# A change to a kernel

A Trainium2 kernel in raw Bass. Each change is traced through the code before it is run; then its result is given, and at the end why.

## The inputs

The reference program's inputs, by name, type and shape:

~~~text
x: float32 [2, 2048, 512]
cond_8: float32 [2, 8]
L0_cond_weight: float32 [8, 512, 512]
L0_cond_mask: float32 [512, 512]
L0_cond_bias: float32 [512]
L0_ffn_w_gate: float32 [2048, 512]
L0_ffn_w_up: float32 [2048, 512]
L0_ffn_w_down: float32 [512, 2048]
~~~

## The kernel

This version passes the check below. Parts that the changes do not touch are left out, as marked.

~~~python
from contextlib import ExitStack
import concourse.bass as bass
from concourse import mybir
F32 = mybir.dt.float32
BF16 = mybir.dt.bfloat16
F16 = mybir.dt.float16
ALU = mybir.AluOpType
ACT = mybir.ActivationFunctionType
AX = mybir.AxisListType
P = 128
BATCH, SEQ, HID, INNER, G = 2, 2048, 512, 2048, 8
TILES = BATCH * SEQ // P
HALF = TILES // BATCH
KH = HID // P
CH = INNER // 512
KI = INNER // P
PIECES = 4
T16 = P // G
BLOCKS = P // T16
EARLY = 6
FIRST = 3
XSLOTS = 8
LATE = TILES - 2
HSLOTS = 3
QSLOTS = 4
PLAIN = 8
SEEDED = 8
PAIR0 = SEEDED // 2
PAIR_END = LATE // 2
COND_C = 6
SUM_BANK = (7, 7, 7)
ROUND = 12582912.0
QMAX = 127.0
FLOOR = 1e-5
GATE, UP, MIX = 4, 0, 6
GA, GB, LAST = (4, 6, 0), (5, 7, 3), (6, 7, UP)
DOWN, UDOWN = 2, 3
PLAIN_BANK = GB[0], DOWN, LAST[0]
GFIRST = 3
GROUPS = HALF - GFIRST
GSTEP = 2 * GFIRST
USTEP = 10
UFIRST = (USTEP - GSTEP) // 2
LATE_SLICES = {(0, 1): (0, 0), (0, 2): (0, 1), (0, 3): (0, 2), (1, 0): (0, 3), (1, 1): (1, 0), (1, 2): (1, 1),
               (1, 3): (1, 2), (2, 0): (1, 3)}
PAIRS = HALF - 2
NB = HID // 2
def cond_bank(t):
    return t % 8 if t < PLAIN or t >= LATE else 2 * ((t // 2 - 7) % 3) + t % 2
def tiles_read(t):
    return t + 1 if t < PLAIN else PLAIN + t - LATE + 1
def apart(j):
    return isinstance(j, int) and j < UDOWN
def down_places(j):
    if apart(j):
        return (DOWN, slice(0, HID // 2)), (DOWN + 1, slice(0, HID // 2))
    return (DOWN, slice(0, HID // 2)), (DOWN, slice(HID // 2, HID))
def pair_banks(r):
    return cond_bank(2 * r), cond_bank(2 * r + 1)
KB = KI // 2
QBUF = 4
LOOP = range(3, 7)
def build(nc, xT, x, y_col, wcond, mask, bias, w_gate, w_up, w_down, out):
    with ExitStack() as ctx:
        def sb(name, shape, dt):
            return ctx.enter_context(nc.sbuf_tensor(name, shape, dt))
        def sem(name):
            return ctx.enter_context(nc.semaphore(name))
        tern_gate = sb("tern_gate", [P, CH, KH, 512], F16)
        tern_up = sb("tern_up", [P, CH, KH, 512], F16)
        tern_down = sb("tern_down", [P, KI, HID], F16)
        mask_sb = tern_down[:, :, :].rearrange("p a n -> p (a n)").bitcast(F32).rearrange("p (b k n) -> p b k n", b=BATCH, k=KH)
        w_bot = sb("w_bot", [P, BATCH, KH, HID], F32)
        qT = sb("qT", [P, TILES, KH, P], F16)
        xT_sb = sb("xT_sb", [P, XSLOTS, KH, P], F32)
        wc = sb("wc", [P, KH, BLOCKS, HID], F32)
        raw_a = wc[:, 0:2].rearrange("p k g n -> p (k g n)").rearrange("p (a n) -> p a n", a=PIECES)
        raw_b = wc[:, 2:4].rearrange("p k g n -> p (k g n)").rearrange("p (a n) -> p a n", a=PIECES)
        low = wc[:, 0:2].rearrange("p k g n -> p (k g n)")
        combo = low[:, 0:4096].bitcast(F16).rearrange("p (i k n) -> p i k n", i=4, k=KB)
        q2T = low[:, 4096:8192].bitcast(F16).rearrange("p (b k n) -> p b k n", b=QBUF, k=KI)
        area = wc[:, 2:4].rearrange("p k g n -> p (k g n)")
        prod = area[:, 0:4096].rearrange("p (b n) -> p b n", b=2)
        qsum = area[:, 4096:6144].bitcast(F16).rearrange("p (i k n) -> p i k n", i=4, k=KB)
        q2 = area[:, 6144:7168].bitcast(F16)
        silu = area[:, 7168:8192].rearrange("p (b n) -> p b n", b=2)
        post = w_bot[:, :].rearrange("p b k n -> p (b k n)")
        shared = post[:, 0:NB]
        gshared = post[:, 512:1536].rearrange("p (q n) -> p q n", q=2)
        gc22 = post[:, 1536:2560].rearrange("p (q n) -> p q n", q=2)
        gsum = post[:, 2560:3584].bitcast(F16).rearrange("p (b i k n) -> p b i k n", b=2, i=4, k=2)
        late = xT_sb[:, :].rearrange("p a k n -> p (a k n)")
        gsilu = late[:, 2048:4096].rearrange("p (q b n) -> p q b n", q=2, b=2)
        gcombo = [late[:, 0:2048].bitcast(F16).rearrange("p (i k n) -> p i k n", i=4, k=2), sb("gcombo", [P, 4, 2, 512], F16)]
        ucombo = ([area[:, 7168:8192].bitcast(F16).rearrange("p (i k n) -> p i k n", i=2, k=2)[:, i] for i in range(2)]
                  + [tern_gate[:, 2 + i, 0:2] for i in range(2)])
        ushared = post[:, 3584:4096]
        result = sb("result", [P, 2, HID], F32)
        bias_diff = sb("bias_diff", [P, NB], F32)
        x_res = sb("x_res", [P, 2, HID], F32)
        h_sb = sb("h_sb", [P, HSLOTS, HID], F32)
        q_sb = sb("q_sb", [P, QSLOTS, HID], F16)
        bias_sb = sb("bias_sb", [P, HID], F32)
        y_sb = sb("y_sb", [P, BATCH], F32)
        fold = sb("fold", [P, T16], F32)
        half_on = sb("half_on", [P, 2], F32)
        mix_w = sb("mix_w", [P, 3 * T16], F32)
        ident = sb("ident", [P, P], BF16)
        ones = sb("ones", [P, P], F32)
        abs_sum = sb("abs_sum", [P, 3, PIECES], F32)
        w_mean = sb("w_mean", [P, 4], F32)
        w_inv = sb("w_inv", [P, 4], F32)
        h_max = sb("h_max", [P, 8], F32)
        h_inv = sb("h_inv", [P, 8], F32)
        h_unit = sb("h_unit", [P, TILES], F32)
        gate_unit = sb("gate_unit", [P, TILES], F32)
        up_step = sb("up_step", [P, TILES], F32)
        out_unit = sb("out_unit", [P, TILES], F32)
        step_inv = sb("step_inv", [P, TILES], F32)
        p_floor = sb("p_floor", [P, TILES], F32)
        p_part = sb("p_part", [P, 2, 2], F32)
        p_max = sb("p_max", [P, 2], F32)
        p_inv = sb("p_inv", [P, 2], F32)
        p_scale = sb("p_scale", [P, 2], F32)
        warm = sb("warm", [P, 1], F32)
        cond_t0 = mask_sb[:, 0].rearrange("p k n -> p (k n)").rearrange("p (i k n) -> p i k n", i=4, k=2)
        shared0 = mask_sb[:, 1, 3].rearrange("p (b n) -> p b n", b=2)
        cond_t = gcombo[1].rearrange("p i k n -> p (i k n)").bitcast(F32).rearrange("p (i k n) -> p i k n", i=4, k=2)
        x_sum = [buf[:, :].rearrange("p b n -> p (b n)").rearrange("p (i k n) -> p i k n", i=4, k=2) for buf in (result, x_res)]
        cond_shared_sb = post[:, 0:512].rearrange("p (b n) -> p b n", b=2)
        x_tail = q_sb[:, :].rearrange("p a n -> p (a n)").bitcast(F32).rearrange("p (b n) -> p b n", b=2)
        ps = ctx.enter_context(nc.psum_tensor("ps", [P, 8, 512], F32))
        s_small = sem("s_small")
        s_bias = sem("s_bias")
        s_mask = [[sem(f"s_mask{b}_{k}") for k in range(KH)] for b in range(BATCH)]
        s_wc = [[sem(f"s_wc{k}_{i}") for i in range(4)] for k in range(KH)]
        s_raw = [[sem(f"s_raw{m}_{a}") for a in range(PIECES)] for m in range(3)]
        s_xT = [sem(f"s_xT{i}") for i in range(XSLOTS)]
        s_qT = [sem(f"s_qT{i}") for i in range(QSLOTS)]
        s_q2T = [sem(f"s_q2T{i}") for i in range(2)]
        s_xres = [sem(f"s_xres{i}") for i in range(2)]
        s_store = [sem(f"s_store{i}") for i in range(2)]
        ident_zero = sem("ident_zero")
        ident_ready = sem("ident_ready")
        fold_ready = sem("fold_ready")
        mix_w_ready = sem("mix_w_ready")
        half_ready = sem("half_ready")
        mix_psum = sem("mix_psum")
        half_copied = sem("half_copied")
        half_merged = sem("half_merged")
        w_bot0_ready = sem("w_bot0_ready")
        w_bot1_ready = sem("w_bot1_ready")
        abs_done = sem("abs_done")
        ones_ready = sem("ones_ready")
        abs_all_done = sem("abs_all_done")
        mean_step = sem("mean_step")
        scaled = sem("scaled")
        scaled_down = sem("scaled_down")
        clipped = sem("clipped")
        tern_done = sem("tern_done")
        cond_psum = sem("cond_psum")
        h_ready = sem("h_ready")
        h_col = sem("h_col")
        bias_diff_ready = sem("bias_diff_ready")
        cond_t_ready = [sem(f"cond_t_ready{b}") for b in range(BATCH)]
        x_sum_ready = sem("x_sum_ready")
        cond_seeded = sem("cond_seeded")
        cond_first = sem("cond_first")
        cond_copied = sem("cond_copied")
        cond_shared = sem("cond_shared")
        cond_shared_out = sem("cond_shared_out")
        cond_u2 = sem("cond_u2")
        cond_summed = sem("cond_summed")
        cond_u3 = sem("cond_u3")
        cond_c22 = sem("cond_c22")
        h_rounded = sem("h_rounded")
        q_ready = sem("q_ready")
        units_ready = sem("units_ready")
        gate_psum = sem("gate_psum")
        up_psum = sem("up_psum")
        silu_ready = sem("silu_ready")
        prod_ready = sem("prod_ready")
        part_ready = sem("part_ready")
        p_col = sem("p_col")
        p_rounded = sem("p_rounded")
        combo_ready = sem("combo_ready")
        sum_ready = sem("sum_ready")
        even_rounded = sem("even_rounded")
        sum3_ready = sem("sum3_ready")
        sum2_ready = sem("sum2_ready")
        ucombo_ready = sem("ucombo_ready")
        up_half_psum = sem("up_half_psum")
        gcombo_ready = [sem(f"gcombo_ready{q}") for q in range(2)]
        gsum_ready = sem("gsum_ready")
        group_psum = [sem(f"group_psum{q}") for q in range(3)]
        gshared_copied = [sem(f"gshared_copied{q}") for q in range(3)]
        gseed_copied = [sem(f"gseed_copied{q}") for q in range(3)]
        gseed_summed = [sem(f"gseed_summed{q}") for q in range(3)]
        gc22_done = [sem(f"gc22_done{q}") for q in range(3)]
        gsilu_ready = [sem(f"gsilu_ready{q}") for q in range(2)]
        shared_copied = sem("shared_copied")
        seed_copied = sem("seed_copied")
        c11_out = sem("c11_out")
        c12_out = sem("c12_out")
        c21_out = sem("c21_out")
        seed_summed = sem("seed_summed")
        c22_done = sem("c22_done")
        c22_scaled = sem("c22_scaled")
        unit_done = sem("unit_done")
        s_xtail = sem("s_xtail")
        s_last = sem("s_last")
        q2_ready = [sem(f"q2_ready{i}") for i in range(2)]
        down_psum = sem("down_psum")
        result_ready = sem("result_ready")
        plain_psum = sem("plain_psum")
        plain_scaled = sem("plain_scaled")
        last_ready = sem("last_ready")
        last_rounded = sem("last_rounded")
        tail_rounded = sem("tail_rounded")
        raws = [raw_a, raw_b, raw_a]
        abs_out = [tern_gate[:, :].rearrange("p c k n -> p c (k n)").bitcast(BF16),
                   tern_up[:, :].rearrange("p c k n -> p c (k n)").bitcast(BF16),
                   tern_down[:, :].rearrange("p (a k) n -> p a (k n)", a=PIECES).bitcast(BF16)]
        terns = [tern_gate[:, :].rearrange("p c k n -> p c (k n)"), tern_up[:, :].rearrange("p c k n -> p c (k n)"),
                 tern_down[:, :].rearrange("p (a k) n -> p a (k n)", a=PIECES)]
        def pair_shared(r):
            return shared0[:, r % 2] if 2 * r < HALF else cond_shared_sb[:, r % 2]
        block = ctx.enter_context(nc.Block())
        @block.sync
        def _(sp):
            def load_xT(t):
                if t >= XSLOTS:
                    sp.wait_ge(cond_psum, t - XSLOTS + 1)
                sp.dma_start(xT_sb[:, t % XSLOTS], xT[t]).then_inc(s_xT[t % XSLOTS], 16)
            def load_mask(b, k):
                sp.dma_start(mask_sb[:, b, k], mask[b, :, k]).then_inc(s_mask[b][k], 16)
            def load_wc(k):
                for i in range(4 if k > 0 else 0):
                    sp.dma_start(wc[:, k, 2 * i:2 * i + 2], wcond[k, :, 2 * i:2 * i + 2]).then_inc(s_wc[k][i], 16)
                load_mask(0, k)
            def load_raw(m, src, a):
                sp.dma_start(raws[m][:, a], src[a]).then_inc(s_raw[m][a], 16)
            def transpose_q(t):
                sp.wait_ge(q_ready, t + 1)
                sp.dma_start_transpose(qT[:, t], q_sb[:, t % QSLOTS]).then_inc(s_qT[t % QSLOTS], 16)
# ... lines 246 to 302 left out
            def transpose_q2(t):
                if t >= QBUF:
                    sp.wait_ge(down_psum, 7 * ((t - QBUF) // 2 + 1))
                for half in range(2):
                    sp.wait_ge(q2_ready[half], t + 1)
                    sp.dma_start_transpose(q2T[:, t % QBUF, KB * half:KB * half + KB, :],
                                           q2[:, 1024 * half:1024 * half + 1024]).then_inc(s_q2T[half], 16)
            def store(t):
                par = t % 2
                sp.wait_ge(result_ready, t + 1)
                sp.dma_start(out[t], result[:, par]).then_inc(s_store[par], 16)
                if t + 2 < LATE:
                    sp.dma_start(x_res[:, par], x[t + 2]).then_inc(s_xres[par], 16)
            for s in range(1, TILES):
                if s % 2 == 1 and s >= 5:
                    store(s - 5)
                    if s >= USTEP - 1:
                        transpose_q2(s - 1)
                    store(s - 4)
                if s % 2 == 0 or s < USTEP - 1:
                    transpose_q2(s - 1)
                if s in (2, 3):
# ... lines 325 to 327 left out
                        sp.wait_ge(s_qT[q], 16 * (TILES // QSLOTS))
                    for i in range(2):
                        sp.dma_start(x_tail[:, i], x[LATE + i]).then_inc(s_xtail, 16)
            transpose_q2(TILES - 1)
            store(LATE - 2)
            sp.wait_ge(last_ready, 1)
            sp.dma_start(out[LATE], h_sb[:, 0]).then_inc(s_last, 16)
            for half in range(2):
                cut = slice(NB * half, NB * half + NB)
                sp.wait_ge(last_ready, 2 + half)
                sp.dma_start(out[LATE + 1][:, cut], h_sb[:, 1, cut]).then_inc(s_last, 16)
            for par in range(2):
                sp.wait_ge(s_store[par], 16 * (LATE // 2))
            sp.wait_ge(s_last, 48)
        @block.gpsimd
        def _(pool):
            nc.gpsimd.memset(ident[:, :], 0.0).then_inc(ident_zero, 1)
            pool.wait_ge(ident_zero, 1)
            nc.gpsimd.affine_select(out=ident[:, :], in_=ident[:, :], compare_op=ALU.not_equal, fill=1.0, base=0,
                                    pattern=[[-1, P]], channel_multiplier=1).then_inc(ident_ready, 1)
            nc.gpsimd.memset(ones[:, :], 1.0).then_inc(ones_ready, 1)
            def combine_gate(q):
                combos, done = gcombo[q], gcombo_ready[q]
                pool.wait_ge(tern_done, PIECES)
                pool.wait_ge(cond_psum, LATE - 2 if q == 0 else LATE)
                for k in range(2):
                    b11, b12 = tern_gate[:, q, k], tern_gate[:, q + 2, k]
                    b21, b22 = tern_gate[:, q, 2 + k], tern_gate[:, q + 2, 2 + k]
                    nc.gpsimd.tensor_tensor(combos[:, 0, k], b12, b11, ALU.subtract).then_inc(done, 1)
                    nc.gpsimd.tensor_tensor(combos[:, 2, k], b22, b12, ALU.subtract).then_inc(done, 1)
                    pool.wait_ge(done, 4 * k + 1)
                    nc.gpsimd.tensor_tensor(combos[:, 1, k], b22, combos[:, 0, k], ALU.subtract).then_inc(done, 1)
                    pool.wait_ge(done, 4 * k + 3)
                    nc.gpsimd.tensor_tensor(combos[:, 3, k], b21, combos[:, 1, k], ALU.subtract).then_inc(done, 1)
            def combine_cond(b):
                b11, b12 = w_bot[:, b, 0:2, 0:NB], w_bot[:, b, 0:2, NB:HID]
                b21, b22 = w_bot[:, b, 2:4, 0:NB], w_bot[:, b, 2:4, NB:HID]
                combos, done = (cond_t0, cond_t)[b], cond_t_ready[b]
                pool.wait_ge((w_bot0_ready, w_bot1_ready)[b], KH)
                nc.gpsimd.tensor_tensor(combos[:, 0], b12, b11, ALU.subtract).then_inc(done, 1)
                nc.gpsimd.tensor_tensor(combos[:, 2], b22, b12, ALU.subtract).then_inc(done, 1)
                pool.wait_ge(done, 1)
                nc.gpsimd.tensor_tensor(combos[:, 1], b22, combos[:, 0], ALU.subtract).then_inc(done, 1)
                pool.wait_ge(done, 3)
                nc.gpsimd.tensor_tensor(combos[:, 3], b21, combos[:, 1], ALU.subtract).then_inc(done, 1)
            def apply_mask(k):
                pool.wait_ge(half_merged, 2 * k + 2)
                pool.wait_ge(s_mask[1][k], 16)
                nc.gpsimd.tensor_tensor(w_bot[:, 1, k], w_bot[:, 1, k], mask_sb[:, 1, k], ALU.mult).then_inc(w_bot1_ready, 1)
            def scale_piece(m, a):
                pool.wait_ge(mean_step, 3 * (m + 1))
                nc.gpsimd.tensor_scalar(raws[m][:, a], raws[m][:, a], w_inv[:, m:m + 1], ROUND, ALU.mult, ALU.add
                                        ).then_inc(scaled, 1)
            def pair_sum(r, i):
                s0, s1, n, sums = 2 * r % XSLOTS, 2 * r % XSLOTS + 1, r - PAIR0, x_sum[r % 2]
                a11, a12, a21, a22 = xT_sb[:, s0, 0:2], xT_sb[:, s0, 2:4], xT_sb[:, s1, 0:2], xT_sb[:, s1, 2:4]
                if i == 0:
                    for slot in (s0, s1):
                        pool.wait_ge(s_xT[slot], 16 * (2 * r // XSLOTS + 1))
                if n >= 2:
                    freed, count = ((cond_shared, n - 1), (cond_u2, n - 1), (cond_u3, n - 1), (cond_psum, 2 * r - 2))[i]
                    pool.wait_ge(freed, count)
                if i in (1, 3):
                    pool.wait_ge(x_sum_ready, 4 * n + (0, 1, 0, 2)[i])
                in0, in1, op = ((a21, a22, ALU.add), (sums[:, 0], a11, ALU.subtract), (a11, a21, ALU.subtract),
                                (a12, sums[:, 1], ALU.subtract))[i]
                nc.gpsimd.tensor_tensor(sums[:, i], in0, in1, op).then_inc(x_sum_ready, 1)
            def first_sums(r):
                pair_sum(r, 0)
                pair_sum(r, 1)
            def last_sums(r):
                pair_sum(r, 2)
                pair_sum(r, 3)
            combine_cond(0)
            for k in range(KH):
                apply_mask(k)
            first_sums(4)
            last_sums(4)
            first_sums(5)
            last_sums(5)
            combine_cond(1)
            first_sums(6)
            for a in range(PIECES):
                scale_piece(0, a)
                last_sums(6 + a)
                first_sums(7 + a)
            for a in range(PIECES):
                scale_piece(1, a)
                last_sums(10 + a)
                first_sums(11 + a)
            last_sums(14)
            b11, b12 = tern_down[:, 0:KB, 0:NB], tern_down[:, 0:KB, NB:HID]
            b21, b22 = tern_down[:, KB:KI, 0:NB], tern_down[:, KB:KI, NB:HID]
            pool.wait_ge(tern_done, 3 * PIECES)
            nc.gpsimd.tensor_tensor(combo[:, 0], b12, b11, ALU.subtract).then_inc(combo_ready, 1)
            nc.gpsimd.tensor_tensor(combo[:, 2], b22, b12, ALU.subtract).then_inc(combo_ready, 1)
            pool.wait_ge(combo_ready, 1)
            nc.gpsimd.tensor_tensor(combo[:, 1], b22, combo[:, 0], ALU.subtract).then_inc(combo_ready, 1)
            pool.wait_ge(combo_ready, 3)
            nc.gpsimd.tensor_tensor(combo[:, 3], b21, combo[:, 1], ALU.subtract).then_inc(combo_ready, 1)
            def unit_of(t):
                pool.wait_ge(p_col, 3 * t + 1)
                nc.gpsimd.tensor_scalar(out_unit[:, t:t + 1], p_max[:, t % 2:t % 2 + 1], up_step[:, t:t + 1], w_mean[:, 2:3],
                                        ALU.mult, ALU.mult).then_inc(unit_done, 1)
            def finish_first(j):
                pool.wait_ge(c11_out, j + 1)
                pool.wait_ge(c12_out, j + 1)
                pool.wait_ge(s_xres[0], 16 * j + 16)
                nc.gpsimd.tensor_tensor(result[:, 0], result[:, 0], x_res[:, 0], ALU.add).then_inc(result_ready, 1)
            def scale_c22(j):
                pool.wait_ge(c22_done, j + 1)
                nc.gpsimd.tensor_scalar(result[:, 1, NB:HID], result[:, 1, NB:HID], out_unit[:, 2 * j + 1:2 * j + 2], 1.0,
                                        ALU.mult, ALU.mult).then_inc(c22_scaled, 1)
            def finish_second(j):
                pool.wait_ge(c21_out, j + 1)
                pool.wait_ge(c22_scaled, j + 1)
                pool.wait_ge(s_xres[1], 16 * j + 16)
                nc.gpsimd.tensor_tensor(result[:, 1], result[:, 1], x_res[:, 1], ALU.add).then_inc(result_ready, 1)
            def finish_plain(i):
                pool.wait_ge(plain_scaled, i + 1)
                pool.wait_ge(s_xres[i], 16 * PAIRS + 16)
                nc.gpsimd.tensor_tensor(result[:, i], result[:, i], x_res[:, i], ALU.add).then_inc(result_ready, 1)
            def add_tiles(g, i):
                t0, t1, b = GSTEP + 2 * g, GSTEP + 2 * g + 1, g % 2
                a11, a12, a21, a22 = qT[:, t0, 0:2], qT[:, t0, 2:4], qT[:, t1, 0:2], qT[:, t1, 2:4]
                if i == 0:
                    if g == 0:
                        pool.wait_ge(cond_psum, TILES)
                        for q in range(QSLOTS):
                            pool.wait_ge(s_qT[q], 16 * ((LATE - 1 - q) // QSLOTS + 1))
                    if g == GROUPS - 1:
                        for q in range(QSLOTS):
                            pool.wait_ge(s_qT[q], 16 * (TILES // QSLOTS))
                    if g >= 2:
                        for q in range(2):
                            pool.wait_ge(group_psum[q], 7 * g - 7)
                    if g >= UFIRST + 2:
                        pool.wait_ge(group_psum[2], 7 * (g - UFIRST) - 7)
                if i in (1, 3):
                    pool.wait_ge(gsum_ready, 4 * g + (0, 1, 0, 2)[i])
                in0, in1, op = ((a21, a22, ALU.add), (gsum[:, b, 0], a11, ALU.subtract), (a11, a21, ALU.subtract),
                                (a12, gsum[:, b, 1], ALU.subtract))[i]
                nc.gpsimd.tensor_tensor(gsum[:, b, i], in0, in1, op).then_inc(gsum_ready, 1)
            def combine_up(k):
                b11, b12, b21, b22 = tern_up[:, 0, k], tern_up[:, 2, k], tern_up[:, 0, 2 + k], tern_up[:, 2, 2 + k]
                if k == 0:
                    pool.wait_ge(prod_ready, 4 * GSTEP)
                    pool.wait_ge(gate_psum, 4 * GSTEP)
                nc.gpsimd.tensor_tensor(ucombo[0][:, k], b12, b11, ALU.subtract).then_inc(ucombo_ready, 1)
                nc.gpsimd.tensor_tensor(ucombo[2][:, k], b22, b12, ALU.subtract).then_inc(ucombo_ready, 1)
                pool.wait_ge(ucombo_ready, 4 * k + 1)
                nc.gpsimd.tensor_tensor(ucombo[1][:, k], b22, ucombo[0][:, k], ALU.subtract).then_inc(ucombo_ready, 1)
                pool.wait_ge(ucombo_ready, 4 * k + 3)
                nc.gpsimd.tensor_tensor(ucombo[3][:, k], b21, ucombo[1][:, k], ALU.subtract).then_inc(ucombo_ready, 1)
            def third_sum(j):
                b0 = 2 * j % QBUF
                pool.wait_ge(sum_ready, 2 * j + 2)
                pool.wait_ge(down_psum, 7 * j - 2)
                nc.gpsimd.tensor_tensor(qsum[:, 3], q2T[:, b0, KB:KI], qsum[:, 1], ALU.subtract).then_inc(sum3_ready, 1)
            def second_sum(j):
                b0 = 2 * j % QBUF
                pool.wait_ge(down_psum, 7 * j - 1)
                nc.gpsimd.tensor_tensor(qsum[:, 2], q2T[:, b0, 0:KB], q2T[:, b0 + 1, 0:KB], ALU.subtract).then_inc(sum2_ready, 1)
            def round_half(t, half):
                pool.wait_ge(p_col, 3 * t + 3)
                cut = prod[:, 0, 1024 * half:1024 * half + 1024]
                nc.gpsimd.tensor_scalar(cut, cut, p_scale[:, 0:1], ROUND, ALU.mult, ALU.add).then_inc(even_rounded, 1)
            def convert_half(t, half):
                if t == LATE and half == 1:
                    pool.wait_ge(tail_rounded, 1)
                else:
                    pool.wait_ge(even_rounded, t - USTEP + 3 + half)
                pool.wait_ge(s_q2T[half], 16 * t)
                cut = slice(1024 * half, 1024 * half + 1024)
                nc.gpsimd.tensor_scalar(q2[:, cut], prod[:, 0, cut], -ROUND, 1.0, ALU.add, ALU.mult).then_inc(q2_ready[half], 1)
            for t in range(USTEP - 1):
                if t % 2 == 0:
                    if GSTEP - 2 <= t:
                        add_tiles((t - GSTEP + 2) // 2, 0)
                        add_tiles((t - GSTEP + 2) // 2, 1)
                    if t >= 4:
                        finish_first((t - 4) // 2)
                else:
                    if t >= 5:
                        scale_c22((t - 5) // 2)
                    if GSTEP - 1 <= t:
                        add_tiles((t - GSTEP + 1) // 2, 3)
                        add_tiles((t - GSTEP + 1) // 2, 2)
                    if t >= 5:
                        finish_second((t - 5) // 2)
                if t in (GSTEP, GSTEP + 1):
                    combine_up(t - GSTEP)
                unit_of(t)
                if t == 1:
                    combine_gate(1)
                if t == 2:
                    combine_gate(0)
            for t in range(USTEP - 1, TILES - 1, 2):
                for half in range(2):
                    round_half(t - 1, half)
                    convert_half(t - 1, half)
                scale_c22((t - 5) // 2)
                add_tiles((t - GSTEP + 1) // 2, 3)
                add_tiles((t - GSTEP + 1) // 2, 2)
                third_sum((t - 3) // 2)
                finish_second((t - 5) // 2)
                unit_of(t)
                second_sum((t - 3) // 2)
                if t + 1 < TILES - 2:
                    add_tiles((t - GSTEP + 3) // 2, 0)
                    add_tiles((t - GSTEP + 3) // 2, 1)
                finish_first((t - 3) // 2)
                if t + 1 < LATE:
                    unit_of(t + 1)
            round_half(LATE, 0)
            for half in range(2):
                convert_half(LATE, half)
            scale_c22(PAIRS - 1)
            finish_second(PAIRS - 1)
            unit_of(LATE)
            unit_of(TILES - 1)
            finish_plain(0)
            finish_plain(1)
        @block.scalar
        def _(act):
            def abs_sum_piece(m, a):
                act.wait_ge(s_raw[m][a], 16)
                if m == 2 and a == 0:
                    act.wait_ge(w_bot1_ready, KH)
                    act.wait_ge(cond_psum, HALF)
                nc.scalar.activation(abs_out[m][:, a], raws[m][:, a], ACT.Abs, accum_out=abs_sum[:, m, a:a + 1]
                                     ).then_inc(abs_done, 1)
            def cond_convert(t):
                slot, q = t % HSLOTS, t % QSLOTS
                if t >= QSLOTS:
                    act.wait_ge(s_qT[q], 16 * (t // QSLOTS))
                nc.scalar.activation(q_sb[:, q], h_sb[:, slot], ACT.Copy, bias=-ROUND).then_inc(q_ready, 1)
            def cond_round(t):
                slot = t % HSLOTS
                act.wait_ge(h_col, 3 * t + 3)
                nc.scalar.activation(h_sb[:, slot], h_sb[:, slot], ACT.Copy, bias=ROUND, scale=h_inv[:, slot:slot + 1]
                                     ).then_inc(h_rounded, 1)
                act.wait_ge(h_rounded, t + 1)
                cond_convert(t)
            def seed_bias(r):
                if r < PAIR0 + 3:
                    act.wait_ge(h_ready, 2 * r - 6)
                else:
                    act.wait_ge(h_rounded, 2 * r - 5)
                act.wait_ge(s_bias, 16)
                nc.scalar.activation(ps[:, pair_banks(r)[1], 0:NB], bias_sb[:, 0:NB], ACT.Copy).then_inc(cond_seeded, 1)
            def copy_first(r):
                b0, b1 = pair_banks(r)
                act.wait_ge(cond_first, r - PAIR0 + 1)
                if r >= PAIR0 + 3:
                    act.wait_ge(h_rounded, 2 * r - 4)
                nc.scalar.activation(ps[:, b0, 0:NB], ps[:, b1, 0:NB], ACT.Copy).then_inc(cond_copied, 1)
            def scale_down(a):
                act.wait_ge(mean_step, 9)
                nc.scalar.activation(raws[2][:, a], raws[2][:, a], ACT.Copy, bias=ROUND, scale=w_inv[:, 2:3]).then_inc(scaled_down, 1)
            def pair_round(r, i):
                t, c = 2 * r + i, 4 + 2 * (r % 2) + i
                act.wait_ge(h_col, 6 * r + 6)
                act.wait_ge(q_ready, t - HSLOTS + 1)
                nc.scalar.activation(h_sb[:, t % HSLOTS], ps[:, pair_banks(r)[i]], ACT.Copy, bias=ROUND, scale=h_inv[:, c:c + 1]
                                     ).then_inc(h_rounded, 1)
            def pair_convert(r):
                act.wait_ge(h_rounded, 2 * r + 2)
                cond_convert(2 * r)
                cond_convert(2 * r + 1)
            def unit_column(s):
                return gate_unit[:, s:s + 1]
            def silu_chunk(s, i):
                n = 4 * s + i
                act.wait_ge(gate_psum, n + 1)
                if s == 0 and i == 0:
                    act.wait_ge(units_ready, 4)
                if n >= 2:
                    act.wait_ge(prod_ready, n - 1)
                bank = (GATE, GATE + 1)[i % 2] if s < GSTEP - 1 else GB[i % 2]
                nc.scalar.activation(silu[:, n % 2], ps[:, bank], ACT.Silu, scale=unit_column(s)).then_inc(silu_ready, 1)
            def copy_gshared(g, q):
                act.wait_ge(group_psum[q], 7 * g + 1)
                if g > 0:
                    act.wait_ge(gc22_done[q], g)
                nc.scalar.activation(gshared[:, q], ps[:, GA[q]], ACT.Copy).then_inc(gshared_copied[q], 1)
            def copy_ushared(n):
                act.wait_ge(group_psum[2], 7 * n + 1)
                if n > 0:
                    act.wait_ge(gc22_done[2], n)
                nc.scalar.activation(ushared, ps[:, GA[2]], ACT.Copy).then_inc(gshared_copied[2], 1)
            def copy_useed(n):
                act.wait_ge(group_psum[2], 7 * n + 2)
                act.wait_ge(prod_ready, 4 * (USTEP + 2 * n - 1) + 3)
                nc.scalar.activation(ps[:, GB[2]], ps[:, GA[2]], ACT.Copy).then_inc(gseed_copied[2], 1)
            def copy_gseed(g, q):
                act.wait_ge(group_psum[q], 7 * g + 2)
                if g == 0:
                    act.wait_ge(silu_ready, 4 * GSTEP)
                nc.scalar.activation(ps[:, GB[q]], ps[:, GA[q]], ACT.Copy).then_inc(gseed_copied[q], 1)
            def silu_block(g, q, i):
                s = GSTEP + 2 * g
                if s + i // 2 == HALF:
                    act.wait_ge(units_ready, 8)
                if i < 3:
                    act.wait_ge(group_psum[q], 7 * g + (3, 6, 7)[i])
                else:
                    act.wait_ge(gc22_done[q], g + 1)
                if g > 0 or i >= 2:
                    act.wait_ge(prod_ready, 4 * s + q + (-3, -1, 1, 3)[i])
                source = (ps[:, GB[q]], ps[:, GB[q]], ps[:, GA[q]], gc22[:, q])[i]
                nc.scalar.activation(gsilu[:, q, i % 2], source, ACT.Silu, scale=unit_column(s + i // 2)
                                     ).then_inc(gsilu_ready[q], 1)
            def round_tile(t, par):
                act.wait_ge(p_col, 3 * t + 3)
                nc.scalar.activation(prod[:, par], prod[:, par], ACT.Copy, bias=ROUND, scale=p_scale[:, par:par + 1]
                                     ).then_inc(p_rounded, 1)
            def round_second_half(t):
                act.wait_ge(p_col, 3 * t + 3)
                cut = prod[:, 0, 1024:2048]
                nc.scalar.activation(cut, cut, ACT.Copy, bias=ROUND, scale=p_scale[:, 0:1]).then_inc(tail_rounded, 1)
            def convert(t, par, half):
                if t < TILES - 1:
                    act.wait_ge(p_rounded, t + 1 if t < USTEP - 2 else USTEP - 2 + (t - USTEP + 3) // 2)
                else:
                    act.wait_ge(last_rounded, half + 1)
                if t > 0:
                    act.wait_ge(s_q2T[half], 16 * t)
                nc.scalar.activation(q2[:, 1024 * half:1024 * half + 1024], prod[:, par, 1024 * half:1024 * half + 1024],
                                     ACT.Copy, bias=-ROUND).then_inc(q2_ready[half], 1)
            def copy_shared(j):
                act.wait_ge(down_psum, 7 * j + 1)
                if j > 0:
                    act.wait_ge(c22_done, j)
                bank, cut = down_places(j)[1]
                nc.scalar.activation(shared, ps[:, bank, cut], ACT.Copy).then_inc(shared_copied, 1)
            def copy_seed(j):
                act.wait_ge(down_psum, 7 * j + 2)
                act.wait_ge(shared_copied, j + 1)
                (abank, acut), (bank, cut) = down_places(j)
                nc.scalar.activation(ps[:, bank, cut], ps[:, abank, acut], ACT.Copy).then_inc(seed_copied, 1)
            def scale_c11(j):
                act.wait_ge(down_psum, 7 * j + (3 if apart(j) else 4))
                act.wait_ge(unit_done, 2 * j + 1)
                if j > 0:
                    act.wait_ge(s_store[0], 16 * j)
                bank, cut = down_places(j)[1]
                nc.scalar.activation(result[:, 0, 0:NB], ps[:, bank, cut], ACT.Copy, scale=out_unit[:, 2 * j:2 * j + 1]
                                     ).then_inc(c11_out, 1)
            def scale_c12(j):
                if apart(j):
                    act.wait_ge(down_psum, 7 * j + 5)
                else:
                    act.wait_ge(c22_done, j + 1)
                bank, cut = down_places(j)[1]
                nc.scalar.activation(result[:, 0, NB:HID], ps[:, bank, cut], ACT.Copy, scale=out_unit[:, 2 * j:2 * j + 1]
                                     ).then_inc(c12_out, 1)
            def scale_c21(j):
                act.wait_ge(down_psum, 7 * j + 7)
                act.wait_ge(unit_done, 2 * j + 2)
                if j > 0:
                    act.wait_ge(s_store[1], 16 * j)
                nc.scalar.activation(result[:, 1, 0:NB], ps[:, DOWN, 0:NB], ACT.Copy, scale=out_unit[:, 2 * j + 1:2 * j + 2]
                                     ).then_inc(c21_out, 1)
            def scale_plain(i):
                act.wait_ge(plain_psum, i + 1)
                act.wait_ge(unit_done, 2 * PAIRS + i + 1)
                act.wait_ge(s_store[i], 16 * PAIRS)
                nc.scalar.activation(result[:, i], ps[:, PLAIN_BANK[i]], ACT.Copy, scale=out_unit[:, 2 * PAIRS + i:2 * PAIRS + i + 1]
                                     ).then_inc(plain_scaled, 1)
            def odd_step(s):
                j = (s - 3) // 2 if s >= 3 else None
                g = (s - GSTEP) // 2 if s >= GSTEP else None
                nxt = (s + 1 - GSTEP) // 2 if GSTEP - 1 <= s < TILES - 1 else None
                if g is not None:
                    for i in (2, 3):
                        for q in range(2):
                            silu_block(g, q, i)
                else:
                    silu_chunk(s, 0)
                    silu_chunk(s, 1)
                if s >= 5:
# ... lines 710 to 783 left out
            def last_step():
                for q in range(2):
                    silu_block(GROUPS - 1, q, 2)
                silu_block(GROUPS - 1, 0, 3)
                scale_c21(PAIRS - 1)
                silu_block(GROUPS - 1, 1, 3)
                round_second_half(LATE)
            def even_half_step(s):
                j, g = (s - 4) // 2, (s - GSTEP) // 2
                for q in range(2):
                    silu_block(g, q, 0)
                round_tile(s - 1, 1)
                convert(s - 1, 1, 0)
                scale_c11(j)
                for q in range(2):
                    silu_block(g, q, 1)
                convert(s - 1, 1, 1)
                scale_c12(j)
# ... lines 802 to 848 left out
            scale_down(3)
            for s in range(0, USTEP, 2):
                even_step(s)
                if s + 1 < USTEP - 1:
                    odd_step(s + 1)
            for s in range(USTEP - 1, TILES - 2, 2):
                odd_half_step(s)
                even_half_step(s + 1)
# ... lines 857 to 864 left out
        def _(dve):
# ... lines 866 to 877 left out
            def merge_halves(k):
                for b in range(BATCH):
                    dve.wait_ge(mix_psum, 2 * k + 2)
                    dve.wait_ge(half_copied, 2 * k + b + 1)
                    nc.vector.scalar_tensor_tensor(out=w_bot[:, b, k], in0=ps[:, MIX + 1], scalar=half_on[:, 1 - b:2 - b],
                                                   in1=w_bot[:, b, k], op0=ALU.mult, op1=ALU.add).then_inc(half_merged, 1)
                    if b == 0:
                        apply_mask(k)
            def apply_mask(k):
                dve.wait_ge(half_merged, 2 * k + 1)
                dve.wait_ge(s_mask[0][k], 16)
                nc.vector.tensor_tensor(w_bot[:, 0, k], w_bot[:, 0, k], mask_sb[:, 0, k], ALU.mult).then_inc(w_bot0_ready, 1)
            def weight_mean(m):
                dve.wait_ge(abs_all_done, m + 1)
                nc.vector.tensor_reduce(w_mean[:, 3:4], ps[:, SUM_BANK[m], 0:PIECES], AX.X, ALU.add).then_inc(mean_step, 1)
                dve.wait_ge(mean_step, 3 * m + 1)
                nc.vector.tensor_scalar(w_mean[:, m:m + 1], w_mean[:, 3:4], 1.0 / (HID * INNER), FLOOR, ALU.mult, ALU.max
                                        ).then_inc(mean_step, 1)
                dve.wait_ge(mean_step, 3 * m + 2)
                nc.vector.reciprocal(w_inv[:, m:m + 1], w_mean[:, m:m + 1]).then_inc(mean_step, 1)
            def ternary_piece(m, a):
                n = PIECES * m + a
                if m < 2:
                    dve.wait_ge(scaled, n + 1)
                else:
                    dve.wait_ge(scaled_down, a + 1)
                nc.vector.tensor_scalar(terns[m][:, a], raws[m][:, a], -ROUND, 1.0, ALU.add, ALU.min).then_inc(clipped, 1)
                dve.wait_ge(clipped, n + 1)
                nc.vector.tensor_scalar(terns[m][:, a], terns[m][:, a], -1.0, None, ALU.max).then_inc(tern_done, 1)
# ... lines 907 to 920 left out
            def bias_difference():
                dve.wait_ge(s_bias, 16)
                nc.vector.tensor_tensor(bias_diff[:, :], bias_sb[:, NB:HID], bias_sb[:, 0:NB], ALU.subtract
                                        ).then_inc(bias_diff_ready, 1)
            def pair_share(r):
                dve.wait_ge(bias_diff_ready, 1)
                if r == PAIR0:
                    dve.wait_ge(w_bot1_ready, KH)
                dve.wait_ge(cond_shared, r - PAIR0 + 1)
                nc.vector.tensor_tensor(pair_shared(r), ps[:, COND_C, 0:NB], bias_diff[:, :], ALU.add
                                        ).then_inc(cond_shared_out, 1)
            def pair_seed(r):
                b0, b1 = pair_banks(r)
                dve.wait_ge(cond_u2, r - PAIR0 + 1)
                dve.wait_ge(cond_shared_out, r - PAIR0 + 1)
                nc.vector.tensor_tensor(ps[:, b0, NB:HID], ps[:, b1, 0:NB], pair_shared(r), ALU.add).then_inc(cond_summed, 1)
            def pair_c22(r):
                b1 = pair_banks(r)[1]
                dve.wait_ge(cond_u3, r - PAIR0 + 1)
                dve.wait_ge(cond_shared_out, r - PAIR0 + 1)
                nc.vector.tensor_tensor(ps[:, b1, NB:HID], ps[:, b1, 0:NB], pair_shared(r), ALU.add).then_inc(cond_c22, 1)
# ... lines 942 to 971 left out
            def column(tensor, s):
                return tensor[:, s:s + 1] if isinstance(s, int) else tensor[:, bass.ds(s, 1)]
# ... lines 974 to 988 left out
            def sum_seed(j):
                dve.wait_ge(down_psum, 7 * j + 4)
                dve.wait_ge(shared_copied, j + 1)
                dve.wait_ge(c11_out, j + 1)
                bank, cut = down_places(j)[1]
                nc.vector.tensor_tensor(ps[:, bank, cut], ps[:, DOWN, 0:NB], shared, ALU.add).then_inc(seed_summed, 1)
            def sum_c22(j):
                first = isinstance(j, int) and j == 0
                dve.wait_ge(down_psum, 7 * j + 6)
                if not first:
                    dve.wait_ge(s_store[1], 16 * j)
                nc.vector.tensor_tensor(result[:, 1, NB:HID], ps[:, DOWN, 0:NB], shared, ALU.add).then_inc(c22_done, 1)
            def finish_last(i, c=None):
                lo, hi = (0, HID) if c is None else (NB * c, NB * c + NB)
                bank = LAST[0] if c is None else LAST[1 + c]
                dve.wait_ge(plain_psum, 3 if c is None else 4 + c)
                dve.wait_ge(s_xtail, 32)
                dve.wait_ge(unit_done, TILES)
                nc.vector.scalar_tensor_tensor(out=h_sb[:, i, lo:hi], in0=ps[:, bank, 0:hi - lo], scalar=column(out_unit, LATE + i),
                                               in1=x_tail[:, i, lo:hi], op0=ALU.mult, op1=ALU.add).then_inc(last_ready, 1)
            def product(s, par, i, g=None, n=None):
# ... lines 1010 to 1012 left out
                else:
                    dve.wait_ge(gsilu_ready[i % 2], 4 * g + 2 * par + i // 2 + 1)
                    source = gsilu[:, i % 2, i // 2]
                up = ps[:, GB[2] if isinstance(s, int) and s == USTEP - 1 and i == 2 else UP + i % 2]
                if n is None:
                    dve.wait_ge(up_psum, 4 * s + i + 1)
                elif i % 2 == 1:
                    dve.wait_ge(up_half_psum, 2 * s + i // 2 + 1 - 2 * USTEP)
                    if isinstance(s, int) and s == TILES - 1 and i == 3:
                        up = ps[:, GB[1]]
# ... lines 1023 to 1032 left out
            def sum_gseed(g, q):
                dve.wait_ge(group_psum[q], 7 * g + 4)
                dve.wait_ge(gshared_copied[q], g + 1)
                dve.wait_ge(gsilu_ready[q], 4 * g + 1)
                nc.vector.tensor_tensor(ps[:, GB[q]], ps[:, GA[q]], gshared[:, q], ALU.add).then_inc(gseed_summed[q], 1)
            def sum_gc22(g, q):
                first = isinstance(g, int) and g == 0
                dve.wait_ge(group_psum[q], 7 * g + 5)
                if not first:
                    dve.wait_ge(gsilu_ready[q], 4 * g)
                nc.vector.tensor_tensor(gc22[:, q], ps[:, GA[q]], gshared[:, q], ALU.add).then_inc(gc22_done[q], 1)
            def sum_useed(n):
                dve.wait_ge(group_psum[2], 7 * n + 4)
                dve.wait_ge(gshared_copied[2], n + 1)
                dve.wait_ge(prod_ready, 8 * n + 4 * USTEP + 1)
                nc.vector.tensor_tensor(ps[:, GB[2]], ps[:, GA[2]], ushared, ALU.add).then_inc(gseed_summed[2], 1)
            def sum_uc22(n):
                dve.wait_ge(group_psum[2], 7 * n + 5)
                dve.wait_ge(prod_ready, 8 * n + 4 * USTEP + 3)
                nc.vector.tensor_tensor(ps[:, GB[2]], ps[:, GA[2]], ushared, ALU.add).then_inc(gc22_done[2], 1)
            def largest_of_all(s, par):
                dve.wait_ge(prod_ready, 4 * s + 4)
                nc.vector.tensor_reduce(p_part[:, par, 0:1], prod[:, par], AX.X, ALU.max, apply_absolute_value=True
                                        ).then_inc(part_ready, 2)
            def largest(s, par, i, lo, hi):
                dve.wait_ge(prod_ready, 4 * s + hi)
                nc.vector.tensor_reduce(p_part[:, par, i:i + 1], prod[:, par, 512 * lo:512 * hi], AX.X, ALU.max,
                                        apply_absolute_value=True).then_inc(part_ready, 1)
            def step(s, par, late=None, j=None, b0=0, g=None):
# ... lines 1062 to 1076 left out
                if j is not None and par == 1:
                    add_blocks(j, 1, b0, b1)
                    if not (isinstance(s, int) and s == USTEP - 1):
                        add_blocks(j, 3, b0, b1)
                if j is not None and par == 0:
# ... lines 1082 to 1131 left out
            def find_scale(s, par, two=True):
                if not (isinstance(s, int) and s < 2):
                    dve.wait_ge(unit_done, s - 1)
                dve.wait_ge(part_ready, 2 * s + 2)
                nc.vector.tensor_scalar(p_max[:, par:par + 1], p_part[:, par, 0:1], p_part[:, par, 1:2] if two else column(p_floor, s),
                                        column(p_floor, s), ALU.max, ALU.max).then_inc(p_col, 1)
                dve.wait_ge(p_col, 3 * s + 1)
                nc.vector.reciprocal(p_inv[:, par:par + 1], p_max[:, par:par + 1]).then_inc(p_col, 1)
                dve.wait_ge(p_col, 3 * s + 2)
                nc.vector.tensor_scalar(p_scale[:, par:par + 1], p_inv[:, par:par + 1], QMAX, None, ALU.mult
                                        ).then_inc(p_col, 1)
            def round_last():
                dve.wait_ge(p_col, 3 * TILES)
                for half in range(2):
                    cut = prod[:, 1, 1024 * half:1024 * half + 1024]
                    nc.vector.tensor_scalar(cut, cut, p_scale[:, 1:2], ROUND, ALU.mult, ALU.add).then_inc(last_rounded, 1)
# ... lines 1148 to 1185 left out
            step(3, 1, j=0, b0=0)
            for s in range(4, USTEP):
                step(s, s % 2, j=(s - 4 + s % 2) // 2, b0=(s - 4 + s % 2) % QBUF,
                     g=(s - GSTEP) // 2 if s >= GSTEP else None)
                if s < 8:
                    unit_step(1, s - 4)
                if s == 7:
                    dve.wait_ge(units_ready, 8)
            for s in range(USTEP, 4 * LOOP[0]):
                half_step(s, s % 2, (s - 4 + s % 2) // 2, (s - 4 + s % 2) % QBUF, (s - GSTEP) // 2, (s - USTEP) // 2)
            for u in LOOP:
                half_step(4 * u, 0, 2 * u - 2, 0, 2 * u - GFIRST, 2 * u - USTEP // 2)
                half_step(4 * u + 1, 1, 2 * u - 1, 2, 2 * u - GFIRST, 2 * u - USTEP // 2)
                half_step(4 * u + 2, 0, 2 * u - 1, 2, 2 * u + 1 - GFIRST, 2 * u + 1 - USTEP // 2)
                half_step(4 * u + 3, 1, 2 * u, 0, 2 * u + 1 - GFIRST, 2 * u + 1 - USTEP // 2)
            for s in range(4 * LOOP[-1] + 4, TILES):
                half_step(s, s % 2, (s - 4 + s % 2) // 2, (s - 4 + s % 2) % QBUF, (s - GSTEP) // 2, (s - USTEP) // 2)
            round_last()
            finish_last(0)
# ... lines 1205 to 1207 left out
        def _(pe):
            def cond_products(t, ks):
                for k in ks:
                    ins = nc.tensor.matmul(ps[:, cond_bank(t)], xT_sb[:, t % XSLOTS, k], w_bot[:, t // HALF, k],
                                           start=(k == 0), stop=(k == KH - 1))
                    if k == KH - 1:
                        ins.then_inc(cond_psum, 1)
            def mix_products(k):
                if k > 0:
                    pe.wait_ge(half_copied, 2 * k)
                    pe.wait_ge(half_merged, 2 * k)
                for half in range(2):
                    for c in range(4):
                        if half == 0:
                            pe.wait_ge(s_wc[k][c], 16)
                        ins = nc.tensor.matmul(ps[32 * c:32 * c + 32, MIX + half], mix_w[:, T16 * half:T16 * half + 32],
                                               wc[:, k, 2 * c + half], start=True, stop=True)
                    ins.then_inc(mix_psum, 1)
            def early_products(k, tiles):
                pe.wait_ge(w_bot0_ready, k + 1)
                for t in tiles:
                    if k == 0:
                        pe.wait_ge(s_xT[t], 16)
                    cond_products(t, [k])
            def tile_of(t, k):
                return qT[:, t, k] if isinstance(t, int) else qT[:, bass.ds(t, 1), k].rearrange("p a n -> p (a n)")
# ... lines 1234 to 1246 left out
            def up_chunk(s, i):
                if not (isinstance(s, int) and s == 0 and i < 2):
                    pe.wait_ge(prod_ready, 4 * s + i - 1)
                bank = UP + i % 2
                if isinstance(s, int) and s == USTEP - 1 and i == 2:
                    bank = GB[2]
                    pe.wait_ge(c12_out, UDOWN)
                for k in range(KH):
                    ins = nc.tensor.matmul(ps[:, bank], tile_of(s, k), tern_up[:, i, k], start=(k == 0), stop=(k == KH - 1))
                ins.then_inc(up_psum, 1)
            def half_chunk(s, i):
                final = isinstance(s, int) and s == TILES - 1 and i == 3
                if final:
                    pe.wait_ge(gsilu_ready[1], 4 * GROUPS - 2)
                else:
                    pe.wait_ge(prod_ready, 4 * s + i - 1)
                for k in range(KH):
                    ins = nc.tensor.matmul(ps[:, GB[1] if final else UP + 1], tile_of(s, k), tern_up[:, i, k], start=(k == 0), stop=(k == KH - 1))
                ins.then_inc(up_half_psum, 1)
            def chunk(s, i):
                gate_chunk(s, i)
                up_chunk(s, i)
# ... lines 1269 to 1359 left out
            def down_cut(t, half, c):
                pe.wait_ge(s_q2T[half], 16 * t + 16)
                if half == 0 and c == 0:
                    pe.wait_ge(prod_ready, 4 * TILES)
                for k in range(KB * half, KB * half + KB):
                    ins = nc.tensor.matmul(ps[:, LAST[1 + c], 0:NB], q2T[:, t % QBUF, k],
                                           tern_down[:, k, NB * c:NB * c + NB], start=(k == 0), stop=(k == KI - 1))
                if half == 1:
                    ins.then_inc(plain_psum, 1)
# ... lines 1369 to 1376 left out
            def abs_total(m):
                if m == 0:
                    pe.wait_ge(ones_ready, 1)
                pe.wait_ge(h_ready, PLAIN)
                pe.wait_ge(abs_done, PIECES * (m + 1))
                if m > 0:
                    pe.wait_ge(mean_step, 3 * m - 2)
                nc.tensor.matmul(ps[:, SUM_BANK[m], 0:PIECES], ones[:, :], abs_sum[:, m], start=True, stop=True
                                 ).then_inc(abs_all_done, 1)
# ... lines 1386 to 1484 left out
            def step(s, odd, j, b0, g, gb):
                first = isinstance(j, int) and j == 0
                for i in range(CH):
# ... lines 1488 to 1499 left out
                    if odd:
# ... lines 1501 to 1504 left out
                        if i >= 1 and g is not None:
                            for q in range(3 if isinstance(s, int) and s == USTEP - 1 else 2):
                                group_product(g + 1, q, i - 1, s + 1, 1 - gb)
                    else:
# ... lines 1509 to 1543 left out
            step(3, 1, 0, 0, None, 0)
            for s in range(4, USTEP):
                g = (s - GSTEP) // 2
                step(s, s % 2, (s - 4 + s % 2) // 2, (s - 4 + s % 2) % QBUF, g if s >= GSTEP - 1 else None, g % 2)
            for s in range(USTEP, 4 * LOOP[0]):
                g = (s - GSTEP) // 2
                (even_half_step, odd_half_step)[s % 2](s, (s - 4 + s % 2) // 2, (s - 4 + s % 2) % QBUF, g, g % 2)
# ... lines 1551 to 1567 left out
def kernel(x, cond_8, L0_cond_weight, L0_cond_mask, L0_cond_bias, L0_ffn_w_gate, L0_ffn_w_up, L0_ffn_w_down):
# ... lines 1569 to 1571 left out
    def a(v):
        return np.ascontiguousarray(v)
# ... lines 1574 to 1591 left out
    aps = {n: nc.dram_tensor(n, v.shape, mybir.dt.from_np(v.dtype), kind="ExternalInput").ap() for n, v in arrays.items()}
    out = nc.dram_tensor("out", (TILES, P, HID), F32, kind="ExternalOutput").ap()
# ... lines 1594 to 1597 left out
~~~

## The check

Each version is built for the chip and then run in the instruction-level simulator with its race detector on. The run must end, and the outputs must be finite and agree with the reference within bounds. A version can fail by a data race, a semaphore race, a deadlock, NaN or inf, wrong values, a read of memory that it has not written, or a refusal by the build. The simulator fills memory that was never written with NaN and refuses most reads of bytes that still belong to an earlier tile. The race detector takes semaphore waits and drains, with what follows from them, as order. Queue order serves between TensorE's matmuls and transposes, except in the row-tile case below; on another engine it does not order a compute instruction's write after an earlier compute instruction's read, whatever the distance. It also counts as data races, when nothing orders them, two engines on one PSUM bank and 32-partition quadrant, reads included; two matmuls from different row tiles of one tiling mode into one bank and quadrant; and two Pool instructions in which different Q7 cores both read or both write the same 16 partitions, the cores being counted from each operand's start partition. A wait on an engine's compute instruction covers its earlier compute instructions. Most reads of SBUF or PSUM bytes last written under another tensor's name are refused, padding included.

## Change 1, to the kernel above

~~~diff
--- before.py
+++ after.py
@@ -39,7 +39,7 @@
 GFIRST = 3
 GROUPS = HALF - GFIRST
 GSTEP = 2 * GFIRST
-USTEP = 10
+USTEP = 8
 UFIRST = (USTEP - GSTEP) // 2
 LATE_SLICES = {(0, 1): (0, 0), (0, 2): (0, 1), (0, 3): (0, 2), (1, 0): (0, 3), (1, 1): (1, 0), (1, 2): (1, 1),
                (1, 3): (1, 2), (2, 0): (1, 3)}
@@ -515,8 +515,9 @@
                         add_tiles((t - GSTEP + 1) // 2, 2)
                     if t >= 5:
                         finish_second((t - 5) // 2)
-                if t in (GSTEP, GSTEP + 1):
-                    combine_up(t - GSTEP)
+                if t == GSTEP:
+                    combine_up(0)
+                    combine_up(1)
                 unit_of(t)
                 if t == 1:
                     combine_gate(1)
~~~

### Trace

1. Hunk 1 changes `USTEP` from 10 to 8. Derived from it: `UFIRST = (8-6)//2 = 1` (was 2), the ranges on all engines, the count offsets for `p_rounded`, `even_rounded`, `up_half_psum` and `prod_ready`, and the step that moves an up chunk to bank 3 (`GB[2]`). Hunk 2 issues both `combine_up` calls at t=6. It touches `ucombo` (silu bytes and `tern_gate[:, 2..3, 0:2]`), `tern_up` and `ucombo_ready`.

2. Does bank 3 come free by step 7? `apart(j)` holds for j=0,1, so bank 3 carries down pairs 0 (steps 3, 4) and 1 (steps 5, 6). Pair 2 at steps 7, 8 lies wholly in bank 2. `up_chunk(7,2)` does `pe.wait_ge(c12_out, UDOWN)`, value 2, which is `scale_c12(1)`. That read waits `down_psum` 12. The bank-3 readers of pair 1 precede it on ScalarE, and a wait on an engine's compute instruction covers its earlier compute instructions. DVE's `sum_seed(1)` waits `c11_out` 2; its wait on the PE side is in unprinted lines. `c12_out` 2 needs nothing from step 7 in the printed lines.

3. Next users of bank 3: `copy_useed(0)` waits `prod_ready` 4*(8-1)+3 = 31, the product of tile 7 chunk 2, which reads bank 3. `sum_useed(0)` waits 33 and `sum_uc22(0)` waits 35, matching the products of tile 8 chunks 0 and 2. The odd chunks of tile 8 wait `up_half_psum` 16+0+1-16 = 1 and 2; tile 31 chunk 3 waits 62+1+1-16 = 48, and 24 tiles times 2 is 48.

4. `combine_up` at t=6: k=0 waits `prod_ready` 24 and `gate_psum` 24. Silu bytes are last read by the product of tile 5, which is count 24. `tern_gate` b12 is last read by gate chunks of tile 5, count 24. Both waits stand before k=1 too. Pool's own earlier reads of b12 in `combine_gate` are covered by `pool.wait_ge(done, 4 * k + 3)`. Inside, k=0 waits 1 and 3, k=1 waits 5 and 7, with eight increments in all. Everything starts at partition 0, so each Q7 core keeps its own lanes.

5. Is `ucombo` written before PE's first group with q=2? That is `group_product(1, 2, ...)` in step 7. Pool issues `add_tiles(1,0)`, `add_tiles(1,1)`, then `finish_first(1)`, then both combines. A wait on `gsum_ready` alone would not cover them; the wait is in `group_product`, which is left out, so no fault can be shown.

6. Pool coverage. Early loop t=0..6 gives `unit_of` 0..6, `finish_first` 0,1, `finish_second` 0 and sums for groups 0 and half of 1. Trip t=7: round and convert tile 6, `scale_c22(1)`, group 1 sums 3 and 2, `third_sum(2)`, `finish_second(1)`, `unit_of(7)`, `second_sum(2)`, `add_tiles(2,·)`, `finish_first(2)`, `unit_of(8)`. Trip 29 ends with `unit_of(29)`; 30 and 31 follow. No index is skipped or doubled.

7. Slot reuse of `gsum`: `add_tiles(3,0)` waits `group_psum[0..1]` 14 and, since 3 >= UFIRST+2, `group_psum[2]` 7*(3-1)-7 = 7, all of group 1. Group 12 waits 7*11-7 = 70, that is ten q=2 groups, 1 to 10. Correct.

8. Rounding: ACT rounds 0..5, then 7, 9. `convert(7)` waits 6+(7-8+3)//2 = 7, and tile 29 waits 6+12 = 18: six plus twelve odd tiles. Pool tile 6 waits `even_rounded` 6-8+3 = 1, then 2; tile 30 half 0 waits 25, after 24 from tiles 6 to 28. `q2` is guarded by `s_q2T` 96 for tile 6.

9. Could the SP queue deadlock? s=7 issues `store(2)`, `transpose_q2(6)`, `store(3)`. `store(2)` needs `finish_first(1)`, done in Pool t=6. `transpose_q2(6)` needs `down_psum` 14 and Pool's converts, which lead trip 7. `store(3)` needs `finish_second(1)`, after `third_sum(2)` with `sum_ready` 6 and `down_psum` 12. `round_half(6)` needs `p_col` 21, whose `find_scale(6)` waits `unit_done` 5. No printed cycle appears.

10. DVE: steps 4..7 still run all of `unit_step(1, 0..3)`, and s=7 waits `units_ready` 8. Half steps 8..11 then follow; the loop's last argument 2u-4 equals (4u-8)//2. At step 7 `add_blocks(2,3)` is skipped and `third_sum(2)` supplies it. `sum_ready` 2j+2 is uniform in j. PE's loop gives g=0 at step 7, hence group 1 in buffer 1, and `even_half_step(8, 2, 0, 1, 1)`.

11. Bodies of `group_product`, `add_blocks`, `odd_half_step`, `half_step`, `even_step`, `odd_step` and others are partly or wholly left out; a literal tied to 10 there cannot be excluded.

12. Every printed count shifts consistently. The riskiest new access is `up_chunk(7,2)` writing bank 3 one step after pair 1 leaves it, closed by `pe.wait_ge(c12_out, UDOWN)`. The remaining doubt is the unseen wait on `ucombo_ready`. The forecast is a pass.

Verdict before the run: it passes the check (chance of passing: 77 in 100).

### Result

The version deadlocked.

~~~text
DeadlockException: Deadlock detected!
simulate(): machine quiescent with 15 timeline(s) still parked — deadlock:
  Core 0: ACT waits for PE, PE waits for ACT.
  Core 0: ACT is stuck at I-1682 (EventSemaphore, just before kernel.py:664): down_psum (Sem240) is 14 and must be >= 15. PE I-5048 (Matmult, kernel.py:1343) would add 1, but comes 12 instructions after I-5034, where PE is stuck; 83 more instructions would add to it.
  Core 0: PE is stuck at I-5034 (Matmult, kernel.py:1256): c12_out (Sem230) is 2 and must be >= 3. ACT I-1719 (Activation, kernel.py:684) would add 1, but comes 23 instructions after I-1682, where ACT is stuck; 11 more instructions would add to it.
  Core 0: DVE is stuck at I-3095 (EventSemaphore, just before kernel.py:1032): up_psum (Sem194) is 30 and must be >= 31. PE I-5037 (Matmult, kernel.py:1256) would add 1, but comes 3 instructions after I-5034, where PE is stuck; 1
~~~

## Trying a fix

PE is parked with `c12_out` at 2 against 3. `up_chunk(7, 2)` now takes the `USTEP - 1` branch and waits `c12_out` for `UDOWN`, which is 3; steps 2 and 12 of the trace read 2. The third increment is `scale_c12(2)`, issued by ACT in step 8. ACT stops first at `copy_shared(2)`: `down_psum` is 14 and must be 15, and that increment follows PE's wait. DVE, short of `up_psum` 31, is a victim; its line is cut after "; 1". Before, step 9 waited for `scale_c12(2)`, issued in step 8. `USTEP = 8` moved the wait without the count. Pairs kept apart use bank 3 in steps 2j+3 and 2j+4, so only pairs 0 and 1 are done with it before step 7. One repair makes `UDOWN` 2, also placing pair 2 in bank 2 alone through `apart`; lowering only the wait would let pair 2 use bank 3.

~~~diff
--- before.py
+++ after.py
@@ -35,5 +35,5 @@
 GATE, UP, MIX = 4, 0, 6
 GA, GB, LAST = (4, 6, 0), (5, 7, 3), (6, 7, UP)
-DOWN, UDOWN = 2, 3
+DOWN, UDOWN = 2, 2
 PLAIN_BANK = GB[0], DOWN, LAST[0]
 GFIRST = 3
~~~

Step 7 then waits for `scale_c12(1)`, which ACT issues in step 6, and pair 2 uses the two halves of bank 2 exactly as pair 3 did at steps 9 and 10. The waits in `scale_c11` and `scale_c12` follow through `apart`. The risk lies in left-out bodies: a literal tied to 10 or 3, or the wait on `ucombo_ready`, may show only after step 7. The printed counts agree, so a pass is likelier. Chance of passing: 80 in 100.

The patched version passed the check.

The patched version passes, keeps `USTEP = 8` and cures the fault; it was not run on a chip. Pair 2 gives up its second bank: `scale_c12(2)` now waits for `c22_done` 3 in place of `down_psum` 19. That no left-out body breaks with the new constants rests on the run, not on the printed lines. The cause says "steps 2 and 12 of the trace read 2"; only step 2 gives that value, step 12 quotes the line.

## Why change 1 failed

A wait can be met only if what it awaits does not itself depend on work queued behind it. The awaited `scale_c12(2)` belongs to the second step of pair 2, and with `UDOWN` 3 `apart(2)` makes it wait for `down_psum` 7*2+5 = 19. PE produces that count only after the chunk at which it waits.

With `USTEP = 10` the wait stood in step 9, after pairs 0, 1 and 2 had used bank 3 in steps 3 to 8, so three increments were reachable.

A chip run would likely hang too (not run): the code's circular wait is one of the unsatisfiable semaphore waits that the Trainium skill's "Debugging Trainium Hangs" lists as a usual cause.

The trace in hindsight. Step 2 went wrong: "`apart(j)` holds for j=0,1" and "value 2". The number was never checked against `DOWN, UDOWN = 2, 3`. With 3, `return isinstance(j, int) and j < UDOWN` admits j=2. Step 2's own placing of pair 2 "at steps 7, 8" would then have shown the cycle.

Its claim that pair 2 "lies wholly in bank 2" is false for the failing version, where its second half is in bank 3; it is true of the patched version. Its remark that `c12_out` 2 "needs nothing from step 7" is true of the count 2, which the run reached, but the line waits for 3.

Step 9's "No printed cycle appears" looked at the SP queue and missed PE against ACT. Step 12 repeats the error by naming `pe.wait_ge(c12_out, UDOWN)` as the line that closes the risk; it is the line where PE stops. Its "Every printed count shifts consistently" is false as well, because the printed `UDOWN` did not shift with `USTEP`.

The other printed counts, in steps 3, 4 and 6 to 8, recount correctly, but step 3's list of the "Next users of bank 3" leaves out pair 2, which `UDOWN` 3 keeps there. Step 6's "Trip 29 ends with `unit_of(29)`" holds only among the `unit_of` calls: `second_sum(13)` and `finish_first(13)` come after it in that trip.

To carry over. When a step constant moves an instruction earlier, read the literal of every constant its waits use. Check that each awaited increment depends on nothing queued behind the wait on the same engine.
